# A change to a kernel

A Trainium2 kernel in raw Bass. Each change is traced through the code before it is run; then its result is given, and at the end why.

## The inputs

From the reference program:

~~~python
kernel_name = 'mk_adaln_ffn_d1_seqx_r8_d5fad7'
~~~

The reference program's inputs, by name, type and shape:

~~~text
x: float32 [16, 128, 128]
cond_64: float32 [16, 64]
mask_BxS_bf1: bool [16, 128]
L0_cond_g_norm: float32 [128]
L0_cond_Wq: float32 [128, 1024]
L0_cond_Wkv: float32 [128, 128]
L0_cond_q_scale: float32 [64]
L0_cond_k_scale: float32 [64]
L0_cond_null_attn_bias: float32 [16]
L0_cond_w0: float32 [1, 128]
L0_cond_b0: float32 [128]
L0_cond_g0: float32 [128]
L0_cond_w1: float32 [128, 128]
L0_cond_b1: float32 [128]
L0_cond_g1: float32 [128]
L0_cond_w2: float32 [128, 16]
L0_cond_b2: float32 [16]
L0_cond_Wout: float32 [1024, 128]
L0_cond_g_out: float32 [128]
L0_ffn_sg: float32 [352, 128]
L0_ffn_su: float32 [352, 128]
L0_ffn_sd: float32 [128, 352]
L0_ffn_rg: float32 [7, 352, 128]
L0_ffn_ru: float32 [7, 352, 128]
L0_ffn_rd: float32 [7, 128, 352]
L0_ffn_wr: float32 [7, 128]
L0_ffn_rb: float32 [7]
~~~

## The kernel

This version passes the check below. Parts that the changes do not touch are left out, as marked.

~~~python
from contextlib import ExitStack
import concourse.bass as bass
from concourse import mybir
ALU = mybir.AluOpType
ACT = mybir.ActivationFunctionType
AX_X = mybir.AxisListType.X
F32 = mybir.dt.float32
F32R = mybir.dt.float32r
I32 = mybir.dt.int32
U32 = mybir.dt.uint32
P = 128
NEG = -1e30
EPS = 1e-5
NORM_GUARD_SQ = 1e-24
RSQRT_MAGIC = float(0x5F3759DF)
def need(eng, sem, value):
    if not isinstance(value, int) or value > 0:
        eng.wait_ge(sem, value)
def adaln_ffn_kernel(nc: bass.Bass, x, cond, mask, g_norm, wq, wkv, q_scale, k_scale, null_bias, w0, b0, g0,
                     w1, b1, g1, w2, b2, wout, g_out, shared_gate, shared_up, shared_down, routed_gate, routed_up, routed_down, router_w, router_bias, out):
    NB, S, D = x.shape
    H = null_bias.shape[0]
    DH = cond.shape[1]
    HD = H * DH
    NE, I, _ = routed_gate.shape
    assert S == P and D == P and 2 * DH == P
    SCALE = 8.0
    KEYS = S + 1
    VW = DH + 1
    HC = 4
    NCH = H // HC
    QT = HD // P
    HALF = QT // 2
    STAGES = 4
    Y_FIRST = NB - STAGES
    PEEL = 4
    CHAIN = 11
    SMALL_DMAS, MLP_DMAS, EXPERT_DMAS = 4, 12, 5
    NULL_ROWS = 5 * H
    ICH = 3
    IC = -(-I // ICH)
    E = NE + 1
    EARLY = 4
    TOP = 2
    ROUTED = (TOP * NB * S + NE * (P - 1)) // P
    TILES = NB + ROUTED
    SHARE_AT, DEST_AT, ROW = D, D + 1, D + 2
    NOWHERE = 1 << 20
    RING = 4
    LAPS = (TILES - NB - RING) // RING
    ctx = ExitStack()
    with ctx:
        def sb(name, shape, dt=F32):
            return ctx.enter_context(nc.sbuf_tensor(name, shape, dt))
        def sem(name):
            return ctx.enter_context(nc.semaphore(name))
        def shared(tile, at, *shape, parts=P):
            n = 1
            for k in shape:
                n *= k
            dims = " ".join(f"d{k}" for k in range(len(shape)))
            return tile[0:parts, at:at + n].rearrange(f"p ({dims}) -> p {dims}", **{f"d{k}": v for k, v in enumerate(shape)})
        bank = [ctx.enter_context(nc.psum_tensor(f"bank{i}", [P, 512], F32)) for i in range(8)]
        bias_dram = nc.dram_tensor("bias_rows", (H, P, 2 * P), F32, kind="Internal").ap()
        sent_dram = nc.dram_tensor("sent_rows", (ROUTED * P, ROW), F32, kind="Internal").ap()
        result_dram = nc.dram_tensor("result_rows", (TOP * NB * S, D), F32, kind="Internal").ap()
# ... lines 67 to 73 left out
        gcol = sb("gcol", [P, 1])
        kq = sb("kq", [P, 3, DH])
        stat = sb("stat", [P, 8, 32])
        kraw = sb("kraw", [P, NB + 1, DH])
        KB = sb("KB", [P, NB, 2, KEYS])
        V1 = sb("V1", [P, NB, VW])
        NV = sb("NV", [NULL_ROWS, H, VW], F32R)
        bias = sb("bias", [P, H, KEYS])
        biasm_space = sb("biasm_space", [P, 2 * H * KEYS])
        BIASM_FREE = 2 * ICH * IC + 2 * ICH * P
        biasm = shared(biasm_space, 0, 2, H, KEYS)
        kdup = shared(biasm_space, 0, NB + 1, 2, DH)
        madd = sb("madd", [P, NB, KEYS])
        b2r = sb("b2r", [P, H])
        nullb = sb("nullb", [P, H])
        w2_sb = sb("w2_sb", [P, H])
        pos = sb("pos", [P, 1])
        bst = sb("bst", [P, 6])
        bmv = sb("bmv", [P, 2])
        brs = sb("brs", [P, 4])
        hrev = sb("hrev", [P, H])
        hrevT = sb("hrevT", [H, 2 * P])
        q_space = sb("q_space", [P, 2 * QT * P])
        qT = shared(q_space, 0, 2, QT * P)
        mlp_w = shared(q_space, 0, 1, P)
        mlp_r = shared(q_space, P, 5, P)
        hA = shared(q_space, 6 * P, P)
        hB = shared(q_space, 7 * P, P)
        sq = sb("sq", [P, QT * P])
        mask_u8 = sq[:, 0:NB * S // 4].bitcast(mask.dtype).rearrange("p (b s) -> p b s", b=NB)
        hsel = sb("hsel", [P, QT, H])
        rn = sb("rn", [P, 2, H])
        norm_in = sb("norm_in", [P, 2, 32])
        p_space = sb("p_space", [P, 2 * H * KEYS])
        Pb = shared(p_space, 0, 2, H, KEYS)
        squares = shared(p_space, 0, NB, D)
        ksq = shared(p_space, H * KEYS, NB + 1, DH)
        null_v = shared(biasm_space, (NB + 1) * 2 * DH, H, VW, parts=NULL_ROWS)
        mx = sb("mx", [P, 2, H])
        pT = sb("pT", [P, 2, HC * P])
        pnT = sb("pnT", [NULL_ROWS, P], F32R)
        pn3 = sb("pn3", [P, NULL_ROWS // H, H], F32R)
        inv_den = sb("inv_den", [P, HC])
        o_space = sb("o_space", [P, 2 * HD])
        o_sb = shared(o_space, 0, 2, HD)
        draw = shared(o_space, 0, 2, ICH * IC)
        oT_space = sb("oT_space", [P, 2 * QT * P])
        oT = shared(oT_space, 0, 2, QT * P)
        graw = shared(oT_space, 0, 2, 2, ICH, D, parts=IC)
        y_sb = xn
        y_squares = xnT[:, :].rearrange("p (b d) -> p b d", b=NB)
        send = (shared(p_space, 0, NB, ROW), shared(biasm_space, BIASM_FREE, NB, ROW))
        GH = sb("GH", [P, E, 2, I], F32R)
        GL = sb("GL", [P, E, 2, I], F32R)
        DT = sb("DT", [IC, E, ICH, D])
        YT = xnT
        yh = sb("yh", [P, 2, P], F32R)
        yl = sb("yl", [P, 2, P], F32R)
        act_sb = shared(sq, 0, 2, I)
        h_sb = shared(biasm_space, 0, 2, ICH * IC)
        hT = shared(biasm_space, 2 * ICH * IC, 2, ICH * P, parts=IC)
# ... lines 135 to 142 left out
        PAD = NB // 2
        EPAD = 4
        L = shared(o_space, 0, NB, NE)
# ... lines 146 to 159 left out
        before = shared(q_space, 2 * P, P)
        ones = shared(q_space, 3 * P, P)
        tile_float = shared(q_space, 4 * P + RING * ROW + 2 * ROUTED, ROUTED)
        TABLE = -(-ROUTED // RING) * RING + 2 * RING
# ... lines 164 to 170 left out
        gor = sb("gor", [P, D])
        dma_x, dma_wq, dma_small, dma_mask, dma_mlp, dma_wo, dma_wr = (sem(n) for n in (
            "dma_x", "dma_wq", "dma_small", "dma_mask", "dma_mlp", "dma_wo", "dma_wr"))
        dma_expert = [sem(f"dma_expert{i}") for i in range(2)]
        bias_stored, bias_loaded, out_stored = sem("bias_stored"), sem("bias_loaded"), sem("out_stored")
        const_made, pool_step, dve_step, act_step, pe_step = (sem(n) for n in (
            "const_made", "pool_step", "dve_step", "act_step", "pe_step"))
        mask_made, null_made, null_split, pn_high, pn_split = (sem(n) for n in (
            "mask_made", "null_made", "null_split", "pn_high", "pn_split"))
        expert_turned, expert_high, expert_low, expert_down = (sem(n) for n in (
            "expert_turned", "expert_high", "expert_low", "expert_down"))
        q_made, q_kept, q_squared, sumsq_made, rnorm_step, rnorm_made = (sem(n) for n in (
            "q_made", "q_kept", "q_squared", "sumsq_made", "rnorm_step", "rnorm_made"))
        biasm_made, scored, biased, maxed, shifted, exped = (sem(n) for n in (
            "biasm_made", "scored", "biased", "maxed", "shifted", "exped"))
        p_turned, p_kept, pn_turned, pn_kept, mixed, den_made, o_kept = (sem(n) for n in (
            "p_turned", "p_kept", "pn_turned", "pn_kept", "mixed", "den_made", "o_kept"))
        o_turned, oT_kept, y_made, y_kept = (sem(n) for n in ("o_turned", "oT_kept", "y_made", "y_kept"))
        yh_made, yl_made, gate_made, up_made, silu_made, h_made, h_turned, hT_kept, down_made, down_kept, fin_made = (
            sem(n) for n in ("yh_made", "yl_made", "gate_made", "up_made", "silu_made", "h_made", "h_turned",
                             "hT_kept", "down_made", "down_kept", "fin_made"))
        (rows_filled, rows_sent, sort_consts, load_made, ranks_made, table_made, row_index_made, send0_made, send1_made,
         tile_turned, dest_kept) = (sem(n) for n in (
             "rows_filled rows_sent sort_consts load_made ranks_made table_made row_index_made send0_made send1_made "
             "tile_turned dest_kept").split())
        rows_loaded = [sem(f"rows_loaded{m}") for m in range(RING)]
        result_sent = [sem(f"result_sent{m}") for m in range(RING)]
        result_loaded = [sem(f"result_loaded{g}") for g in range(NB // 4)]
        (mlp_normed, mlp_active, mlp_turned, mlp_kept, mlp_made, hrev_made, w_scaled, x_centred, x_squared, x_normed,
         x_turned, xT_kept, kv_made, k_kept, k_squared, k_normed, k_turned, kT_kept, kT_odd_kept, y_centred, y_squared, y_normed,
         y_turned, yT_kept, router_turned, router_kept, logits_made, gap_made, gap_exped) = (sem(n) for n in (
             "mlp_normed mlp_active mlp_turned mlp_kept mlp_made hrev_made w_scaled x_centred x_squared x_normed "
             "x_turned xT_kept kv_made k_kept k_squared k_normed k_turned kT_kept kT_odd_kept y_centred y_squared y_normed "
             "y_turned yT_kept router_turned router_kept logits_made gap_made gap_exped").split())
        block = ctx.enter_context(nc.Block())
        def spread(ap, n):
            return ap.unsqueeze(2).to_broadcast([ap.shape[0], ap.shape[1], n])
        def row(v, n=P):
            return bass.AP(v.tensor, v.offset, [[0, n], [1, v.shape[-1]]])
        def run_steps(eng, step):
            for t in range(PEEL):
                step(t, t % 2, lambda k, t=t: 0 <= t - k < NB)
            with eng.Fori(0, (NB - PEEL) // 2) as i:
                for p in range(2):
                    step(2 * i + (PEEL + p), p, lambda k: True)
            for t in range(NB, NB + STAGES):
                step(t, t % 2, lambda k, t=t: 0 <= t - k < NB)
        def turned_bank(t, c):
            return (5, 0, 1, 2)[c] if isinstance(t, int) and t == NB + 1 else 5
        def run_tiles(eng, step):
            def single(u):
                step(u, u % RING, u // RING, lambda k: None if not 0 <= u - k < TILES else
                     "shared" if u - k < NB else "routed")
            for u in range(RING):
# ... lines 225 to 235 left out
        def load_expert(sp, e, p):
            full = (ICH - 1) * IC
            if isinstance(e, int) and e == 0:
                ups, down = (shared_gate, shared_up), shared_down
            else:
                ups = tuple(w[bass.ds(e - 1, 1), :, :].rearrange("a i d -> (a i) d") for w in (routed_gate, routed_up))
                down = routed_down[bass.ds(e - 1, 1), :, :].rearrange("a h i -> (a h) i")
            for k, src in enumerate(ups):
                sp.dma_start(graw[:, p, k, 0:ICH - 1, :],
                             src[0:full, :].rearrange("(c p) d -> p c d", p=IC)).then_inc(dma_expert[p], 16)
                sp.dma_start(graw[0:I - full, p, k, ICH - 1, :], src[full:I, :]).then_inc(dma_expert[p], 16)
            sp.dma_start(draw[:, p, 0:I], down).then_inc(dma_expert[p], 16)
        @block.sync
        def _(sp):
# ... lines 250 to 254 left out
            sp.dma_start(kq[:, 1, :], row(k_scale)).then_inc(dma_small, 16)
            sp.dma_start(kraw[:, NB, :], row(cond[0, :])).then_inc(dma_small, 16)
            sp.dma_start(null_v[:, :, 0:DH], bass.AP(cond.tensor, cond[1, :].offset,
                                                     [[0, NULL_ROWS], [0, H], [1, DH]])).then_inc(dma_small, 16)
            for e in range(E):
                need(sp, expert_turned, 3 * (e - 1))
                load_expert(sp, e, e % 2)
            sp.wait_ge(const_made, 19)
            sp.dma_start(sent_dram.rearrange("(t p) c -> p t c", p=P),
                         fill_row[:, :].unsqueeze(1).to_broadcast([P, ROUTED, ROW])).then_inc(rows_filled, 16)
            def load_rows(r, m):
                sp.dma_start(rows_in[:, m, :], sent_dram[bass.ds(r * P, P), :]).then_inc(rows_loaded[m], 16)
# ... lines 267 to 286 left out
                             xs[:, 4 * g:4 * g + 4, :]).then_inc(out_stored, 16)
            sp.wait_ge(out_stored, 16 * (NB // 4))
        @block.gpsimd
        def _(pool):
            done = 0
            def own(ins):
                nonlocal done
                done += 1
                ins.then_inc(pool_step, 1)
                pool.wait_ge(pool_step, done)
            own(nc.gpsimd.memset(ident[:, :], 0.0))
            nc.gpsimd.affine_select(out=ident[:, :], in_=ident[:, :], compare_op=ALU.not_equal, fill=1.0, base=0,
                                    pattern=[[-1, P]], channel_multiplier=1).then_inc(const_made, 1)
            own(nc.gpsimd.memset(hsel[:, :, :], 1.0))
            own(nc.gpsimd.affine_select(out=hsel[:, :, :], in_=hsel[:, :, :], compare_op=ALU.is_ge, fill=0.0, base=0,
                                        pattern=[[2 * DH, QT], [-DH, H]], channel_multiplier=1))
            nc.gpsimd.affine_select(out=hsel[:, :, :], in_=hsel[:, :, :], compare_op=ALU.is_ge, fill=0.0, base=DH - 1,
                                    pattern=[[-2 * DH, QT], [DH, H]], channel_multiplier=-1).then_inc(const_made, 1)
            nc.gpsimd.iota(pos[:, :], pattern=[[0, 1]], base=P - 1, channel_multiplier=-1,
                           allow_small_or_imprecise_dtypes=True).then_inc(const_made, 1)
            nc.gpsimd.iota(iota7[:, :], pattern=[[1, NE]], base=0, channel_multiplier=0,
                           allow_small_or_imprecise_dtypes=True).then_inc(const_made, 1)
            nc.gpsimd.memset(V1[:, :, DH:VW], 1.0).then_inc(const_made, 1)
            nc.gpsimd.memset(draw[:, :, I:ICH * IC], 0.0).then_inc(const_made, 1)
            nc.gpsimd.memset(KB[:, :, :, :], 0.0).then_inc(const_made, 1)
            nc.gpsimd.memset(hrevT[:, P:2 * P], NEG).then_inc(const_made, 1)
            nc.gpsimd.memset(fill_row[:, 0:DEST_AT], 0.0).then_inc(const_made, 1)
            nc.gpsimd.memset(madd[:, :, S:KEYS], 0.0).then_inc(const_made, 1)
            nc.gpsimd.memset(null_v[:, :, DH:VW], 1.0).then_inc(const_made, 1)
            nc.gpsimd.memset(NV[:, :, :].bitcast(F32), 0.0).then_inc(const_made, 1)
            nc.gpsimd.memset(pn3[:, :, :].bitcast(F32), 0.0).then_inc(const_made, 1)
            nc.gpsimd.memset(fill_row[:, DEST_AT:ROW].bitcast(I32), NOWHERE).then_inc(const_made, 1)
            nc.gpsimd.iota(iota_tile[:, :], pattern=[[1, ROUTED]], base=0, channel_multiplier=0,
                           allow_small_or_imprecise_dtypes=True).then_inc(const_made, 1)
            nc.gpsimd.iota(dest[:, :, :], pattern=[[NB * S, TOP], [S, NB]], base=0, channel_multiplier=1).then_inc(const_made, 1)
            nc.gpsimd.memset(row_index[:, :, :], 0).then_inc(const_made, 1)
            nc.gpsimd.memset(dest_ring[:, :], 0).then_inc(const_made, 1)
            nc.gpsimd.memset(tile_expert[:, :], 1).then_inc(const_made, 1)
            pool.wait_ge(dma_wq, 48)
            nc.gpsimd.tensor_scalar(wkv_sb[:, :], wkv_sb[:, :], gcol[:, 0:1], None, ALU.mult).then_inc(w_scaled, 1)
            nc.gpsimd.tensor_scalar(wq_sb[:, :], wq_sb[:, :], gcol[:, 0:1], None, ALU.mult).then_inc(w_scaled, 1)
            pool.wait_ge(w_scaled, 2)
            pool.wait_ge(dma_small, 16 * SMALL_DMAS)
            pool.wait_ge(const_made, 19)
            for at in (0, 2 * H, 4 * H):
                rows = slice(at, at + H)
                nc.gpsimd.affine_select(out=null_v[rows, :, :], in_=null_v[rows, :, :], compare_op=ALU.is_equal, fill=0.0,
                                        base=0, pattern=[[-1, H], [0, VW]], channel_multiplier=1).then_inc(null_made, 1)
            pool.wait_ge(hrev_made, 1)
            pool.dma_start(bias_dram, hrevT[:, :].unsqueeze(1).to_broadcast([H, P, 2 * P])).then_inc(bias_stored, 16)
# ... lines 337 to 342 left out
            pool.wait_ge(dma_mlp, 16 * MLP_DMAS)
            def step(t, p, on):
                for c in range(NCH):
                    heads = slice(c * HC, (c + 1) * HC)
                    if on(1):
                        pool.wait_ge(maxed, NCH * (t - 1) + c + 1)
                        v = Pb[:, 1 - p, heads, :]
                        nc.gpsimd.tensor_tensor(v, v, spread(mx[:, 1 - p, heads], KEYS),
                                                ALU.subtract).then_inc(shifted, 1)
                    if on(0):
                        nc.gpsimd.tensor_tensor(biasm[:, p, heads, :], bias[:, heads, :],
                                                madd[:, bass.ds(t, 1), :].to_broadcast([P, HC, KEYS]),
                                                ALU.add).then_inc(biasm_made, 1)
# ... lines 356 to 361 left out
            nc.gpsimd.affine_select(out=before[:, :], in_=ones[:, :], compare_op=ALU.is_gt, fill=0.0, base=0,
                                    pattern=[[1, P]], channel_multiplier=-1).then_inc(sort_consts, 1)
            pool.wait_ge(sort_consts, 4)
            pool.wait_ge(y_normed, 2)
# ... lines 366 to 368 left out
            for k, made in ((0, send0_made), (1, send1_made)):
                pool.wait_ge(made, 3)
                for b in range(NB):
                    nc.gpsimd.indirect_dma_start(
                        out=sent_dram[:, :], out_offset=bass.IndirectOffsetOnAxis(ap=row_index[:, k, b:b + 1], axis=0),
                        in_=send[k][:, b, :], in_offset=None).then_inc(rows_sent, 16)
            def send_result(r, m):
                pool.wait_ge(down_kept, r + (NB + 1))
                nc.gpsimd.indirect_dma_start(
                    out=result_dram[:, :], out_offset=bass.IndirectOffsetOnAxis(ap=dest_ring[:, m:m + 1], axis=0),
                    in_=result[:, m, :], in_offset=None, bounds_check=TOP * NB * S - 1,
                    oob_is_err=False).then_inc(result_sent[m], 16)
            for r in range(ROUTED):
                send_result(r, r % RING)
        def keep_expert(act, e):
            for k in range(2):
                act.wait_ge(expert_turned, 3 * e + k + 1)
                nc.scalar.activation(GH[:, bass.ds(e, 1), k, :].rearrange("p a i -> p (a i)"), bank[5 + k][:, 0:I],
                                     ACT.Copy).then_inc(expert_high, 1)
            act.wait_ge(expert_turned, 3 * e + 3)
            nc.scalar.activation(DT[:, bass.ds(e, 1), :, :].rearrange("p a c d -> p (a c d)"),
                                 bank[5][0:IC, 0:ICH * P], ACT.Copy).then_inc(expert_down, 1)
        @block.scalar
        def _(act):
# ... lines 393 to 408 left out
            for g in range(NB // 4):
                act.wait_ge(x_turned, g + 1)
                nc.scalar.activation(xnT[:, g * 512:(g + 1) * 512], bank[g % 4][:, :], ACT.Copy).then_inc(xT_kept, 1)
            act.wait_ge(mlp_normed, 2)
            nc.scalar.activation(hA[:, :], hA[:, :], ACT.Silu).then_inc(mlp_active, 1)
            act.wait_ge(k_kept, 4)
            act.wait_ge(dma_small, 16 * SMALL_DMAS)
            nc.scalar.activation(ksq[:, :, :], kraw[:, :, :], ACT.Square).then_inc(k_squared, 1)
            keep_expert(act, 0)
            for g in range(1, NB // 4, 2):
# ... lines 419 to 426 left out
            def square_y(k):
                b = slice(0, Y_FIRST) if k == 0 else slice(Y_FIRST, NB)
                act.wait_ge(y_centred, k + 1)
                nc.scalar.activation(y_squares[:, b, :], y_sb[:, b, :], ACT.Square).then_inc(y_squared, 1)
            def step(t, p, on):
                q = 1 - p
                def keep_q(c):
                    if on(0):
                        half = slice(c * HALF * P, (c + 1) * HALF * P)
                        act.wait_ge(q_made, 2 * t + c + 1)
                        need(act, scored, NCH * (t - 1))
                        nc.scalar.activation(qT[:, p, half], bank[4][:, :], ACT.Copy).then_inc(q_kept, 1)
                        act.wait_ge(q_kept, 2 * t + c + 1)
                        need(act, sumsq_made, t)
                        nc.scalar.activation(sq[:, half], qT[:, p, half], ACT.Square).then_inc(q_squared, 1)
                def exp(c, back=1):
                    if on(back):
                        act.wait_ge(shifted, NCH * (t - back) + c + 1)
                        v = Pb[:, q if back == 1 else p, c * HC:(c + 1) * HC, :]
                        nc.scalar.activation(v, v, ACT.Exp).then_inc(exped, 1)
                def prepare(k):
                    if isinstance(t, int) and t < 2:
                        keep_expert(act, EARLY + 2 * t + k)
                def keep_pn():
                    if on(2):
                        act.wait_ge(pn_turned, t - 1)
                        need(act, mixed, NCH * (t - 2))
                        nc.scalar.activation(pnT[:, :], bank[7][0:NULL_ROWS, 0:P], ACT.Copy).then_inc(pn_kept, 1)
                def keep_pT(c):
                    if on(2):
                        n = NCH * (t - 2) + c
                        act.wait_ge(p_turned, n + 1)
                        need(act, mixed, n - 1)
                        nc.scalar.activation(pT[:, c % 2, :], bank[turned_bank(t, c)][:, :], ACT.Copy).then_inc(p_kept, 1)
                def keep_oT(c):
                    if on(3):
                        act.wait_ge(o_turned, 2 * (t - 3) + c + 1)
                        need(act, y_made, t - 3)
                        nc.scalar.activation(oT[:, q, c * HALF * P:(c + 1) * HALF * P], bank[4][:, :],
                                             ACT.Copy).then_inc(oT_kept, 1)
                exp(3, back=2)
                keep_q(0)
                keep_pn()
                keep_pT(0)
                prepare(0)
                keep_q(1)
                exp(0)
                keep_pT(1)
                exp(1)
                keep_pT(2)
                keep_oT(0)
                keep_pT(3)
                exp(2)
                keep_oT(1)
                prepare(1)
                if isinstance(t, int) and t == NB + 1:
                    square_y(0)
            run_steps(act, step)
            square_y(1)
            for g in range(NB // 4):
                act.wait_ge(y_turned, g + 1)
                nc.scalar.activation(YT[:, g * 512:(g + 1) * 512], bank[g % 4][:, :], ACT.Copy).then_inc(yT_kept, 1)
            act.wait_ge(y_normed, 2)
            nc.scalar.activation(send[1][:, :, 0:D], y_sb[:, :, :], ACT.Copy).then_inc(send1_made, 1)
            act.wait_ge(gap_made, 1)
            nc.scalar.activation(share[:, 1, :], share[:, 3, :], ACT.Exp).then_inc(gap_exped, 1)
            def step(u, m, lap, kind):
                if kind(3):
# ... lines 495 to 497 left out
                    nc.scalar.activation(hT[:, (m - 3) % 2, :], bank[4 + (m - 3) % 2][0:IC, 0:ICH * P],
                                         ACT.Copy).then_inc(hT_kept, 1)
                if kind(0):
                    need(act, up_made, u - 1)
                    if kind(0) == "shared":
                        src = YT[:, bass.ds(u * P, P)]
                    else:
                        act.wait_ge(tile_turned, u - (NB - 1))
                        src = bank[6][:, 0:P]
                    nc.scalar.activation(yh[:, m % 2, :], src, ACT.Copy).then_inc(yh_made, 1)
                if kind(1):
                    n = u - 1
# ... lines 510 to 514 left out
        def _(dve):
            done = 0
            def own(ins):
                nonlocal done
                done += 1
                ins.then_inc(dve_step, 1)
                dve.wait_ge(dve_step, done)
            def rsqrt(y, v, tmp, own):
                own(nc.vector.tensor_scalar(tmp.bitcast(I32), v.bitcast(I32), 1, None, ALU.logical_shift_right))
                own(nc.vector.tensor_scalar(y.bitcast(I32), tmp.bitcast(I32), -1.0, RSQRT_MAGIC, ALU.mult, ALU.add))
                for k in range(3):
                    own(nc.vector.tensor_tensor(tmp, y, y, ALU.mult))
                    own(nc.vector.scalar_tensor_tensor(tmp, tmp, -0.5, v, ALU.mult, ALU.mult))
                    last = nc.vector.scalar_tensor_tensor(y, tmp, 1.5, y, ALU.add, ALU.mult)
                    if k < 2:
                        own(last)
                return last
            def low_expert(e):
                for k in range(2):
                    dve.wait_ge(expert_high, 2 * e + k + 1)
                    nc.vector.tensor_tensor(GL[:, bass.ds(e, 1), k, :].rearrange("p a i -> p (a i)"),
                                            bank[5 + k][:, 0:I],
                                            GH[:, bass.ds(e, 1), k, :].rearrange("p a i -> p (a i)").bitcast(F32),
                                            ALU.subtract).then_inc(expert_low, 1)
            dve.wait_ge(dma_mask, 16)
            nc.vector.tensor_scalar(madd[:, :, 0:S], mask_u8[:, :, :], 1.0, -NEG, ALU.subtract, ALU.mult).then_inc(mask_made, 1)
            def layer_norm_small(g):
                own(nc.vector.bn_stats(bst[:, :], hA[:, :]))
                own(nc.vector.bn_aggr(bmv[:, :], bst[:, :]))
                own(nc.vector.tensor_scalar(brs[:, 0:1], bmv[:, 1:2], EPS, None, ALU.add))
                own(rsqrt(brs[:, 1:2], brs[:, 0:1], brs[:, 2:3], own))
                own(nc.vector.tensor_scalar(hA[:, :], hA[:, :], bmv[:, 0:1], brs[:, 1:2], ALU.subtract, ALU.mult))
                nc.vector.tensor_tensor(hA[:, :], hA[:, :], mlp_r[:, g, :], ALU.mult).then_inc(mlp_normed, 1)
# ... lines 548 to 556 left out
            dve.wait_ge(dma_mlp, 16 * MLP_DMAS)
            dve.wait_ge(const_made, 19)
            own(nc.vector.scalar_tensor_tensor(hA[:, :], mlp_r[:, 4, :], pos[:, 0:1], mlp_r[:, 0, :], ALU.mult, ALU.add))
            layer_norm_small(1)
# ... lines 561 to 570 left out
            for g in range(NB // 4):
                dve.wait_ge(kv_made, g + 1)
                kv = bank[g % 4][:, :].rearrange("p (b n) -> p b n", b=4)
                nc.vector.tensor_copy(kraw[:, 4 * g:4 * g + 4, :], kv[:, :, 0:DH])
                nc.vector.tensor_copy(V1[:, 4 * g:4 * g + 4, 0:DH], kv[:, :, DH:2 * DH]).then_inc(k_kept, 1)
            dve.wait_ge(mlp_turned, 2)
            nc.vector.tensor_copy(hB[:, :], bank[7][:, 0:P]).then_inc(mlp_kept, 1)
# ... lines 578 to 614 left out
            def y_part(k):
                return slice(0, Y_FIRST) if k == 0 else slice(Y_FIRST, NB)
            def centre_y(k):
                b = y_part(k)
                dve.wait_ge(y_kept, b.stop)
                own(nc.vector.tensor_reduce(ma[:, b], y_sb[:, b, :], AX_X, ALU.add))
                own(nc.vector.tensor_scalar(ma[:, b], ma[:, b], 1.0 / D, None, ALU.mult))
                nc.vector.tensor_tensor(y_sb[:, b, :], y_sb[:, b, :], spread(ma[:, b], D), ALU.subtract).then_inc(y_centred, 1)
            def scale_y(k):
                b = y_part(k)
                dve.wait_ge(y_squared, k + 1)
                own(nc.vector.tensor_reduce(va[:, b], y_squares[:, b, :], AX_X, ALU.add))
                own(nc.vector.tensor_scalar(va[:, b], va[:, b], 1.0 / D, EPS, ALU.mult, ALU.add))
                own(rsqrt(ra[:, b], va[:, b], ta[:, b], own))
                own(nc.vector.tensor_tensor(y_sb[:, b, :], y_sb[:, b, :], spread(ra[:, b], D), ALU.mult))
            def gain_y(k):
                b = y_part(k)
                nc.vector.tensor_tensor(y_sb[:, b, :], y_sb[:, b, :], gor[:, :].unsqueeze(1).to_broadcast([P, b.stop - b.start, D]),
                                        ALU.mult).then_inc(y_normed, 1)
            def step(t, p, on):
                q = 1 - p
                def scores(c):
                    if on(1):
                        n = NCH * (t - 1) + c
                        dve.wait_ge(scored, n + 1)
                        dve.wait_ge(biasm_made, n + 1)
                        if c == 0:
                            dve.wait_ge(rnorm_made, t)
                            need(dve, p_turned, NCH * (t - 2))
                            need(dve, pn_split, t - 2)
                            need(dve, shifted, NCH * (t - 2))
                        for k in range(HC):
                            h = c * HC + k
                            src = bank[2 * (c % 2) + k // 2][:, (k % 2) * KEYS:(k % 2 + 1) * KEYS]
                            last = nc.vector.scalar_tensor_tensor(Pb[:, q, h, :], src, rn[:, q, h:h + 1],
                                                                  biasm[:, q, h, :], ALU.mult, ALU.add)
                        last.then_inc(biased, 1)
                        dve.wait_ge(biased, n + 1)
                        nc.vector.tensor_reduce(mx[:, q, c * HC:(c + 1) * HC], Pb[:, q, c * HC:(c + 1) * HC, :],
                                                AX_X, ALU.max).then_inc(maxed, 1)
                def prepare(k):
                    if isinstance(t, int) and t < 2:
                        low_expert(EARLY + 2 * t + k)
                def split_pn():
                    if on(2):
                        dve.wait_ge(exped, NCH * (t - 1))
                        need(dve, pn_turned, t - 2)
                        nc.vector.tensor_copy(pn3[:, 0, :], Pb[:, p, :, S]).then_inc(pn_high, 1)
                        dve.wait_ge(pn_high, t - 1)
                        nc.vector.tensor_copy(pn3[:, 2, :], pn3[:, 0, :].bitcast(F32))
                        nc.vector.tensor_tensor(pn3[:, 4, :], Pb[:, p, :, S], pn3[:, 0, :].bitcast(F32),
                                                ALU.subtract).then_inc(pn_split, 1)
                def keep_o(c):
                    if on(2):
                        n = NCH * (t - 2) + c
                        dve.wait_ge(mixed, n + 1)
                        av = bank[6][:, 0:HC * VW].rearrange("p (h d) -> p h d", h=HC)
                        need(dve, o_kept, n)
                        nc.vector.reciprocal(inv_den[:, :], av[:, :, DH]).then_inc(den_made, 1)
                        dve.wait_ge(den_made, n + 1)
                        if isinstance(t, int) and t == 2:
                            dve.wait_ge(expert_turned, 3 * E)
                        if c == 0:
                            need(dve, o_turned, 2 * (t - 3))
                        nc.vector.tensor_tensor(o_sb[:, p, c * HC * DH:(c + 1) * HC * DH].rearrange("p (h d) -> p h d", h=HC),
                                                av[:, :, 0:DH], spread(inv_den[:, :], DH), ALU.mult).then_inc(o_kept, 1)
                def keep_y():
                    if on(4):
                        dve.wait_ge(y_made, t - 3)
                        nc.vector.tensor_copy(y_sb[:, bass.ds(t - 4, 1), :].rearrange("p a d -> p (a d)"),
                                              bank[7][:, 0:D]).then_inc(y_kept, 1)
                def norms():
                    if on(0):
                        links = 0
                        def link(ins):
                            nonlocal links
                            links += 1
                            ins.then_inc(rnorm_step, 1)
                            dve.wait_ge(rnorm_step, CHAIN * t + links)
                        dve.wait_ge(sumsq_made, t + 1)
                        link(nc.vector.tensor_scalar(norm_in[:, 0, 0:H], bank[7][:, 0:H], NORM_GUARD_SQ, None, ALU.max))
                        rsqrt(rn[:, p, :], norm_in[:, 0, 0:H], norm_in[:, 1, 0:H], link).then_inc(rnorm_made, 1)
                        assert links == CHAIN
                split_pn()
                if isinstance(t, int) and t == NB + 1:
                    centre_y(0)
                elif isinstance(t, int) and t == NB + 2:
                    scale_y(0)
                scores(0)
                scores(1)
                prepare(0)
                keep_o(0)
                keep_y()
                keep_o(1)
                scores(2)
                norms()
                keep_o(2)
                scores(3)
                keep_o(3)
                prepare(1)
                if isinstance(t, int) and t == NB + 2:
                    gain_y(0)
            run_steps(dve, step)
            centre_y(1)
            scale_y(1)
            gain_y(1)
            dve.wait_ge(router_turned, 1)
            nc.vector.tensor_copy(router_wT[:, 0:NE], bank[4][:, 0:NE]).then_inc(router_kept, 1)
            for k in range(TOP):
                nc.vector.tensor_copy(send[k][:, :, DEST_AT].bitcast(I32), dest[:, k, :]).then_inc((send0_made, send1_made)[k], 1)
            dve.wait_ge(logits_made, 1)
            own(nc.vector.tensor_tensor(L[:, :, :], bank[5][:, 0:NB * NE].rearrange("p (b e) -> p b e", b=NB),
                                        rbr[:, :].unsqueeze(1).to_broadcast([P, NB, NE]), ALU.add))
            for k in range(TOP):
                own(nc.vector.tensor_reduce(best[:, k, :], L[:, :, :], AX_X, ALU.max))
                own(nc.vector.tensor_tensor(equal[:, :, :], L[:, :, :], spread(best[:, k, :], NE), ALU.is_equal))
                own(nc.vector.scalar_tensor_tensor(equal[:, :, :], equal[:, :, :], -float(NE),
# ... lines 732 to 776 left out
            own(nc.vector.tensor_reduce(tile_float[:, :], passed[:, :, :], AX_X, ALU.add))
            nc.vector.tensor_scalar(tile_expert[:, RING:RING + ROUTED], tile_float[:, :], 1.0, None, ALU.add).then_inc(table_made, 1)
            own(nc.vector.memset(h_sb[:, :, I:ICH * IC], 0.0))
            def step(u, m, lap, kind):
# ... lines 781 to 824 left out
        def _(pe):
            def turn(out, in_):
                n = in_.shape[0]
                return nc.tensor.transpose(out, in_, ident[0:n, 0:n])
            def mm(out, a, b, start, stop):
                return nc.tensor.matmul(out, a, b, start=start, stop=stop, skip_group_check=True)
            def bias_layer(k, w):
                pe.wait_ge(mlp_active, k + 1)
                turn(bank[7][:, 0:P], hA[:, :]).then_inc(mlp_turned, 1)
                pe.wait_ge(mlp_kept, k + 1)
                mm(bank[7][:, 0:w.shape[1]], hB[:, :], w, True, True).then_inc(mlp_made, 1)
            pe.wait_ge(const_made, 19)
            pe.wait_ge(dma_mlp, 16 * MLP_DMAS)
            def expert(n):
                p, first = n % 2, n == 0
                pe.wait_ge(dma_expert[p], 16 * EXPERT_DMAS * (n // 2 + 1))
                for k in range(2):
                    if not first:
                        pe.wait_ge(expert_low, 2 * (n - 1) + k + 1)
                        pe.wait_ge(expert_down, n)
                    for c in range(ICH):
                        w = min(IC, I - c * IC)
                        last = turn(bank[5 + k][:, c * IC:c * IC + w], graw[0:w, p, k, c, :])
                    last.then_inc(expert_turned, 1)
                pe.wait_ge(expert_low, 2 * n + 1)
                for c in range(ICH):
                    last = turn(bank[5][0:IC, c * P:(c + 1) * P], draw[:, p, c * IC:(c + 1) * IC])
# ... lines 852 to 866 left out
            pe.wait_ge(mlp_kept, 3)
            turn(bank[7][0:H, 0:P], hrev[:, :]).then_inc(mlp_turned, 1)
            expert(0)
            pe.wait_ge(k_normed, 1)
# ... lines 871 to 882 left out
            def step(t, p, on):
# ... lines 884 to 886 left out
                def scores(c):
                    if on(1):
                        n = NCH * (t - 1) + c
                        pe.wait_ge(q_kept, 2 * t)
                        need(pe, biased, n - 1)
                        for k in range(2):
                            tile = 2 * c + k
                            last = mm(bank[2 * (c % 2) + k][:, 0:2 * KEYS], qT[:, q, tile * P:(tile + 1) * P],
                                      KB[:, bass.ds(t - 1, 1), :, :].rearrange("p a k n -> p (a k n)"), True, True)
                        last.then_inc(scored, 1)
                def queries(c):
                    if on(0):
                        if c == 0:
                            need(pe, oT_kept, 2 * (t - 3))
                        else:
                            pe.wait_ge(q_kept, 2 * t + 1)
                        for k in range(HALF):
                            tile = c * HALF + k
                            last = mm(bank[4][:, k * P:(k + 1) * P], wq_sb[:, tile * P:(tile + 1) * P],
                                      xnT[:, bass.ds(t * P, P)], True, True)
                        last.then_inc(q_made, 1)
                def prepare(k):
                    if isinstance(t, int) and t < 2:
                        expert(EARLY + 2 * t + k)
                def turn_pn():
                    if on(2):
                        pe.wait_ge(pn_split, t - 1)
                        need(pe, rnorm_made, min(t, NB) if isinstance(t, int) else t)
                        turn(bank[7][0:NULL_ROWS, 0:P], pn3[:, :, :].rearrange("p a h -> p (a h)").bitcast(F32)).then_inc(pn_turned, 1)
                def turn_p(c):
                    if on(2):
                        n = NCH * (t - 2) + c
                        pe.wait_ge(exped, n + 1)
                        at = turned_bank(t, c)
                        if at == 5:
                            need(pe, p_kept, n)
                        for k in range(HC):
                            last = turn(bank[at][:, k * P:(k + 1) * P], Pb[:, p, c * HC + k, 0:S])
                        last.then_inc(p_turned, 1)
                def mix(c):
                    if on(2):
                        n = NCH * (t - 2) + c
                        pe.wait_ge(p_kept, n + 1)
                        pe.wait_ge(pn_kept, t - 1)
                        need(pe, o_kept, n)
                        mm(bank[6][:, 0:HC * VW], pnT[:, :],
                           NV[:, c * HC:(c + 1) * HC, :].rearrange("p h d -> p (h d)"), True, False)
                        for k in range(HC):
                            last = mm(bank[6][:, k * VW:(k + 1) * VW], pT[:, c % 2, k * P:(k + 1) * P],
                                      V1[:, bass.ds(t - 2, 1), :].rearrange("p a d -> p (a d)"), False, k == HC - 1)
                        last.then_inc(mixed, 1)
                def project():
                    if on(4):
                        if not isinstance(t, int) or t - 2 < NB:
                            pe.wait_ge(pn_kept, t - 1)
                        pe.wait_ge(oT_kept, 2 * (t - 3))
                        for k in range(QT):
                            last = mm(bank[7][:, 0:D], oT[:, p, k * P:(k + 1) * P], wo_sb[:, k, :], k == 0, k == QT - 1)
                        last.then_inc(y_made, 1)
                def sum_squares():
                    if on(0):
                        pe.wait_ge(q_squared, 2 * t + 2)
                        need(pe, y_kept, t - 3)
                        if not isinstance(t, int) or t >= 2:
                            pe.wait_ge(pn_kept, t - 1)
                        for k in range(QT):
                            last = mm(bank[7][:, 0:H], sq[:, k * P:(k + 1) * P], hsel[:, k, :], k == 0, k == QT - 1)
                        last.then_inc(sumsq_made, 1)
                def turn_o(c):
                    if on(3):
                        if c == 0:
                            pe.wait_ge(o_kept, NCH * (t - 2))
                            pe.wait_ge(q_kept, 2 * t + 2 if not isinstance(t, int) or t < NB else 2 * NB)
                        need(pe, oT_kept, 2 * (t - 3) + c)
                        for k in range(HALF):
                            tile = c * HALF + k
                            last = turn(bank[4][:, k * P:(k + 1) * P], o_sb[:, q, tile * P:(tile + 1) * P])
                        last.then_inc(o_turned, 1)
                if isinstance(t, int) and t == NB + 1:
                    for c in range(NCH - 1):
                        turn_p(c)
                    turn_pn()
                    turn_p(NCH - 1)
                    mix(0)
                    mix(1)
                    project()
                    turn_o(0)
                    mix(2)
                    mix(3)
                    turn_o(1)
                    return
                scores(0)
                queries(0)
                turn_pn()
                turn_p(0)
                scores(1)
                prepare(0)
                queries(1)
                mix(0)
                turn_p(1)
                project()
                mix(1)
                scores(2)
                turn_p(2)
                sum_squares()
                mix(2)
                turn_o(0)
                turn_p(3)
                scores(3)
                mix(3)
                turn_o(1)
                prepare(1)
            run_steps(pe, step)
            turn(bank[4][:, 0:NE], router_sb[:, :]).then_inc(router_turned, 1)
            for b in range(NB):
                pe.wait_ge(y_normed, 1 if b < Y_FIRST else 2)
                last = turn(bank[b // 4][:, (b % 4) * P:(b % 4 + 1) * P], y_sb[:, b, :])
                if b % 4 == 3:
                    last.then_inc(y_turned, 1)
            pe.wait_ge(router_kept, 1)
            for b in range(NB):
                if b % 4 == 0:
                    pe.wait_ge(yT_kept, b // 4 + 1)
                last = mm(bank[5][:, b * NE:(b + 1) * NE], YT[:, b * P:(b + 1) * P], router_wT[:, 0:NE], True, True)
            last.then_inc(logits_made, 1)
            pe.wait_ge(load_made, 1)
            pe.wait_ge(sort_consts, 4)
            load_flat = load[:, :, :].rearrange("p b e -> p (b e)")
            mm(bank[6][:, 0:NB * NE], before[:, :], load_flat, True, True)
            mm(bank[7][:, 0:NB * NE], ones[:, :], load_flat, True, True).then_inc(ranks_made, 1)
            expert_of = {}
            expert_regs = [pe.alloc_register(f"expert_reg{k}") for k in range(2 * RING)]
            def step(u, m, lap, kind):
                if m == 0 and (not isinstance(u, int) or u >= NB) and kind(0) != "shared":
                    pe.load(expert_regs, tile_expert[0:1, bass.ds(u - NB, 2 * RING)])
                    for at in range(-3, RING - 1):
                        expert_of[at] = pe.snap(expert_regs[at + RING], min_val=1, max_val=NE)
                if kind(0) == "routed":
                    r = u - NB
                    pe.wait_ge(rows_loaded[m], 16 * (lap - NB // RING + 1))
                    pe.wait_ge(yl_made, u)
                    turn(bank[6][:, 0:P], rows_in[:, m, 0:D]).then_inc(tile_turned, 1)
                if kind(1):
                    n, q = u - 1, (m - 1) % 2
# ... lines 1031 to 1033 left out
                    for k, made in ((0, gate_made), (1, up_made)):
# ... lines 1035 to 1037 left out
                        mm(o, yh[:, q, :], low, False, False)
                        mm(o, yl[:, q, :], high, False, True).then_inc(made, 1)
                if kind(3):
                    n, q = u - 3, (m - 3) % 2
# ... lines 1042 to 1057 left out
_INS = ['x', 'cond_64', 'mask_BxS_bf1', 'L0_cond_g_norm', 'L0_cond_Wq', 'L0_cond_Wkv', 'L0_cond_q_scale',
# ... lines 1059 to 1061 left out
_OUTS = [((16, 128, 128), 'float32')]
def kernel(**inputs):
# ... lines 1064 to 1069 left out
    for name in _INS:
        a = _np.ascontiguousarray(inputs[name])
        arrays[f"in_{name}_dram"] = a
        args.append(nc.dram_tensor(f"in_{name}_dram", a.shape, _mybir.dt.from_np(a.dtype), kind="ExternalInput").ap())
    for i, (shape, dtype) in enumerate(_OUTS):
        dt = _mybir.dt.from_np(_np.dtype(dtype))
        args.append(nc.dram_tensor(f"out_{i}_dram", shape, dt, kind="ExternalOutput").ap())
# ... lines 1077 to 1081 left out
~~~

## The check

Each version is built for the chip and then run in the instruction-level simulator with its race detector on. The run must end, and the outputs must be finite and agree with the reference within bounds. A version can fail by a data race, a semaphore race, a deadlock, NaN or inf, wrong values, a read of memory that it has not written, or a refusal by the build. The simulator fills memory that was never written with NaN and refuses most reads of bytes that still belong to an earlier tile.

## Change 1, to the kernel above

~~~diff
--- before.py
+++ after.py
@@ -32,6 +32,7 @@
     QT = HD // P
     HALF = QT // 2
     STAGES = 4
+    GROUPS = 4
     Y_FIRST = NB - STAGES
     PEEL = 4
     CHAIN = 11
@@ -101,7 +102,8 @@
         hB = shared(q_space, 7 * P, P)
         sq = sb("sq", [P, QT * P])
         mask_u8 = sq[:, 0:NB * S // 4].bitcast(mask.dtype).rearrange("p (b s) -> p b s", b=NB)
-        hsel = sb("hsel", [P, QT, H])
+        hsel = sb("hsel", [P, QT // GROUPS, P // GROUPS])
+        sums_sb = kraw[:, 0:2, :].rearrange("p a d -> p (a d)")
         rn = sb("rn", [P, 2, H])
         norm_in = sb("norm_in", [P, 2, 32])
         p_space = sb("p_space", [P, 2 * H * KEYS])
@@ -189,6 +191,7 @@
         yh_made, yl_made, gate_made, up_made, silu_made, h_made, h_turned, hT_kept, down_made, down_kept, fin_made = (
             sem(n) for n in ("yh_made", "yl_made", "gate_made", "up_made", "silu_made", "h_made", "h_turned",
                              "hT_kept", "down_made", "down_kept", "fin_made"))
+        sums_kept, sums_turned = sem("sums_kept"), sem("sums_turned")
         (rows_filled, rows_sent, sort_consts, load_made, ranks_made, table_made, row_index_made, send0_made, send1_made,
          tile_turned, dest_kept) = (sem(n) for n in (
              "rows_filled rows_sent sort_consts load_made ranks_made table_made row_index_made send0_made send1_made "
@@ -299,9 +302,9 @@
                                     pattern=[[-1, P]], channel_multiplier=1).then_inc(const_made, 1)
             own(nc.gpsimd.memset(hsel[:, :, :], 1.0))
             own(nc.gpsimd.affine_select(out=hsel[:, :, :], in_=hsel[:, :, :], compare_op=ALU.is_ge, fill=0.0, base=0,
-                                        pattern=[[2 * DH, QT], [-DH, H]], channel_multiplier=1))
+                                        pattern=[[2 * DH, QT // GROUPS], [-DH, P // GROUPS]], channel_multiplier=1))
             nc.gpsimd.affine_select(out=hsel[:, :, :], in_=hsel[:, :, :], compare_op=ALU.is_ge, fill=0.0, base=DH - 1,
-                                    pattern=[[-2 * DH, QT], [DH, H]], channel_multiplier=-1).then_inc(const_made, 1)
+                                    pattern=[[-2 * DH, QT // GROUPS], [DH, P // GROUPS]], channel_multiplier=-1).then_inc(const_made, 1)
             nc.gpsimd.iota(pos[:, :], pattern=[[0, 1]], base=P - 1, channel_multiplier=-1,
                            allow_small_or_imprecise_dtypes=True).then_inc(const_made, 1)
             nc.gpsimd.iota(iota7[:, :], pattern=[[1, NE]], base=0, channel_multiplier=0,
@@ -458,6 +461,10 @@
                         act.wait_ge(p_turned, n + 1)
                         need(act, mixed, n - 1)
                         nc.scalar.activation(pT[:, c % 2, :], bank[turned_bank(t, c)][:, :], ACT.Copy).then_inc(p_kept, 1)
+                def keep_sums():
+                    if on(0):
+                        act.wait_ge(sumsq_made, t + 1)
+                        nc.scalar.activation(sums_sb[:, :], bank[7][:, 0:P], ACT.Copy).then_inc(sums_kept, 1)
                 def keep_oT(c):
                     if on(3):
                         act.wait_ge(o_turned, 2 * (t - 3) + c + 1)
@@ -466,14 +473,15 @@
                                              ACT.Copy).then_inc(oT_kept, 1)
                 exp(3, back=2)
                 keep_q(0)
+                keep_pT(0)
                 keep_pn()
-                keep_pT(0)
                 prepare(0)
                 keep_q(1)
                 exp(0)
                 keep_pT(1)
                 exp(1)
                 keep_pT(2)
+                keep_sums()
                 keep_oT(0)
                 keep_pT(3)
                 exp(2)
@@ -691,8 +699,10 @@
                             links += 1
                             ins.then_inc(rnorm_step, 1)
                             dve.wait_ge(rnorm_step, CHAIN * t + links)
-                        dve.wait_ge(sumsq_made, t + 1)
-                        link(nc.vector.tensor_scalar(norm_in[:, 0, 0:H], bank[7][:, 0:H], NORM_GUARD_SQ, None, ALU.max))
+                        dve.wait_ge(sums_turned, t + 1)
+                        sums = bank[7][:, P:2 * P].rearrange("p (j m) -> p j m", j=GROUPS)[:, :, 0:H // GROUPS]
+                        link(nc.vector.tensor_scalar(norm_in[:, 0, 0:H].rearrange("p (i j r) -> p i j r", j=GROUPS, r=2),
+                                                     sums.rearrange("p j (i r) -> p i j r", r=2), NORM_GUARD_SQ, None, ALU.max))
                         rsqrt(rn[:, p, :], norm_in[:, 0, 0:H], norm_in[:, 1, 0:H], link).then_inc(rnorm_made, 1)
                         assert links == CHAIN
                 split_pn()
@@ -707,8 +717,8 @@
                 keep_y()
                 keep_o(1)
                 scores(2)
+                keep_o(2)
                 norms()
-                keep_o(2)
                 scores(3)
                 keep_o(3)
                 prepare(1)
@@ -950,8 +960,14 @@
                         if not isinstance(t, int) or t >= 2:
                             pe.wait_ge(pn_kept, t - 1)
                         for k in range(QT):
-                            last = mm(bank[7][:, 0:H], sq[:, k * P:(k + 1) * P], hsel[:, k, :], k == 0, k == QT - 1)
+                            i, j = divmod(k, GROUPS)
+                            last = mm(bank[7][j * (P // GROUPS):(j + 1) * (P // GROUPS), 0:P], hsel[:, i, :],
+                                      sq[:, k * P:(k + 1) * P], i == 0, k >= QT - GROUPS)
                         last.then_inc(sumsq_made, 1)
+                def turn_sums():
+                    if on(0):
+                        pe.wait_ge(sums_kept, t + 1)
+                        turn(bank[7][:, P:2 * P], sums_sb[:, :]).then_inc(sums_turned, 1)
                 def turn_o(c):
                     if on(3):
                         if c == 0:
@@ -977,9 +993,9 @@
                     return
                 scores(0)
                 queries(0)
-                turn_pn()
                 turn_p(0)
                 scores(1)
+                turn_pn()
                 prepare(0)
                 queries(1)
                 mix(0)
@@ -991,6 +1007,7 @@
                 sum_squares()
                 mix(2)
                 turn_o(0)
+                turn_sums()
                 turn_p(3)
                 scores(3)
                 mix(3)
~~~

### Trace

**Step 1. The diff, in order.**
- `GROUPS = 4` is new.
- `hsel` goes from `[P, QT, H]` to `[P, QT // GROUPS, P // GROUPS]`. `sums_sb` is a view of `kraw[:, 0:2, :]`.
- Semaphores `sums_kept` and `sums_turned` are new.
- The two `affine_select` patterns of `hsel` take the new shape.
- ACT gets `keep_sums` after `keep_pT(2)`, reading bank 7. `keep_pT(0)` now comes before `keep_pn()`.
- DVE `norms` waits `sums_turned` and reads bank 7 columns 128..255. `keep_o(2)` now comes before `norms()`.
- PE `sum_squares` swaps operands and writes four partition blocks of bank 7. `turn_sums` is added after `turn_o(0)`. `turn_pn` moves after `scores(1)`.

**Step 2. Sizes.** `keep_q` copies a half of HALF*P columns from a 512-column bank, so HALF=4, QT=8, HD=1024. DH=64 gives H=16 and NCH=4. The output shape gives NB=16. `hsel` is [128, 2, 32], which is 64 floats where 128 stood. `sums_sb` is 2*64=128 floats, [128,128], F32. No space is added.

**Step 3. Does `hsel` select the right heads?** The first select keeps 128i - 64m + p >= 0, the second keeps 63 - 128i + 64m - p >= 0. Together m = 2i + p//64. For i=0 the ones sit in columns 0 and 1, for i=1 in columns 2 and 3. Columns 4..31 are zero, not unwritten, since `memset` covers the whole tile first. The chain is `own`, `own`, then `const_made`, so the count of 19 is unchanged.

**Step 4. Matmul shapes and result.** k=0 has i=0, j=0: `hsel[:, 0, :]` [128,32] is stationary and `sq` tile 0 [128,128] is moving, giving bank 7 partitions 0..31, columns 0..127. k=3 goes to partitions 96..127. k=5 has i=1, j=1: partitions 32..63, rows 2 and 3 of the block. Tile k holds heads 2k and 2k+1 = 8i+2j+r, which land at partition 32j+2i+r. Each output is a 32-partition column tile starting at 0, 32, 64 or 96, the positions which the Trainium skill's "TensorE: Matmul & The Clock Gate" lists. Both operands are plain F32 with K=128, so there is one row tile only.

**Step 5. Do four open groups in one bank destroy each other?** k=0..3 start, k=4..7 accumulate. The start of k=1 falls while group 0 is open. By the skill's "PSUM — Partial Sum Buffer", a start clears bits over the bank in only the quadrants written, and groups in different quadrants are independent. Group j owns quadrant j, so k=4 still finds its bits set. Stops are k>=4, one per group. No partial sum is lost.

**Step 6. The transpose and the DVE view.** `turn(bank[7][:, P:2 * P], sums_sb[:, :])` puts sum (query, 32j+2i+r) at column 128+32j+2i+r. All inputs are finite: rows 4..31 of each block are zero sums. The view takes 4 of 32 columns per j, splits them into i=2, r=2, and orders i,j,r. The output view is 8i+2j+r, the head number. Both are [128,2,4,2]. DVE has one PSUM input and writes SBUF, which is legal. Links: 1 plus 10 from `rsqrt` = 11 = CHAIN.

**Step 7. Is `kraw` free at the first `keep_sums`?** `ksq` reads it on ACT itself, earlier in order. DVE reads it for the normalised keys in left-out lines. `keep_sums` at t=0 waits `sumsq_made` >= 1, which PE signals after `pe.wait_ge(k_normed, 1)`. The exact reads before `k_normed` are left out. On what is printed, the write follows them. The null key row `kraw[:, NB, :]` is not touched.

**Step 8. Can `sums_sb` be overwritten while PE reads it?** ACT at t+1 waits `sumsq_made` >= t+2, signalled by `sum_squares(t+1)`, which sits behind `turn_sums(t)` on PE. The skill states that matmuls complete in program order. ACT's write to PE's read is ordered by `sums_kept` >= t+1.

**Step 9. Bank 7 through a middle step, t=6.** `turn_pn` waits `rnorm_made` >= 6, so `norms(5)` has read columns 128..255 and `keep_y(5)` lies before it. `keep_pn` reads; `project` waits `pn_kept` >= 5. `keep_y(6)` makes `y_kept`=3; `sum_squares` waits `y_kept` >= 3. `keep_sums` waits `sumsq_made` >= 7; `turn_sums` waits `sums_kept` >= 7; `norms` waits `sums_turned` >= 7. No two engines share the bank in time. Between, PE writes only banks 6 and 4.

**Step 10. Bank 7 at t=1, where `turn_pn` is off.** What keeps `sum_squares(1)` from `norms(0)`'s read? PE `scores(2)` has n=2 and needs `biased` >= 1; DVE gives that in `scores(0)` of step 1, after `dve.wait_ge(rnorm_made, t)` with t=1. `scores(2)` precedes `sum_squares` on PE, which closes it. At t=0, earlier users of bank 7 are partly left out.

**Step 11. Do the new waits form a cycle?** At t=6, `turn_sums` needs `keep_sums`. ACT before it needs `keep_pT(2)` (PE `turn_p(2)`, earlier), `exp(1)` (`shifted`, from DVE `scores(1)` and Pool), and `sumsq_made` (earlier on PE). `sum_squares` needs `keep_y`, which DVE reaches after `keep_o(0)` on `mix(0)`. DVE `norms` needs `scores(2)` and `keep_o(2)` first; those need PE `scores(2)` and `mix(2)`, both before `turn_sums`. `mix(2)` needs `p_kept` of chunk 2, which ACT issues before `keep_sums`. `turn_o(0)` needs `o_kept` from the previous step and `q_kept` 14, from `keep_q(1)`. Later, `keep_oT(0)` needs `turn_o(0)`, already before `turn_sums`. No edge points backward.

**Step 12. The swaps.** PE now does `turn_p(0)`, `scores(1)`, `turn_pn`; ACT does `keep_pT(0)`, `keep_pn`. `turn_p(0)` needs `exped` chunk 0 and `p_kept` n, both from earlier ACT work. `scores(1)` needs `biased` for the previous step's chunks only. `keep_pn` needs `mixed` of step t-1, done earlier. `mix(0)` waits on both `p_kept` and `pn_kept`, so their order is free. `pT` slot 0 is held by `mixed` n-1.

**Step 13. The ends.** At t=0 and 1, `prepare(1)` follows `turn_sums` and `norms` on each engine, and `expert` uses banks 5 and 6. At t=16, `on(0)` is false, so all new calls are off together. At t=17 PE takes its own branch: `turn_p(0)`..`turn_p(2)`, `turn_pn`. Bank 0 for `turn_p(1)` was read by DVE `scores(2)` at t=16. `mix(3)` at t=16 waited for `keep_o(2)`, which is still behind `scores(2)`. The moved `norms` leaves that chain intact. Sixteen increments per new semaphore match sixteen waits.

**Step 14. Weighing.** No fault follows from the printed lines. The riskiest new access is the ACT write into `kraw` at t=0, closed by `act.wait_ge(sumsq_made, t + 1)` behind PE's `k_normed` wait. Next is the interleaved accumulation in bank 7, closed by one quadrant per group. Remaining doubt lies in the left-out `kraw` reads and the builder's handling of the partition-96 output. The forecast is a pass.

Verdict before the run: it passes the check (chance of passing: 84 in 100).

### Result

The version failed with a data race.

~~~text
PsumBankConflict: PSUM bank conflict (core 0): Activation READ(bank5) and the earlier PE WRITE(bank5) both use PSUM bank 5, partitions 0-31, and nothing orders them: the earlier instruction is PE instruction #178 and engine Activation is only synchronized with PE instructions through #168.
Prior Instruction I-2944 :  PE Matmult out=[dt.float32@bank5_set+384:[[512, 128], [1, 128]]] in=[dt.float32@ident_set:[[128, 128], [1, 128]], dt.float32@p_space_set+387:[[4128, 128], [1, 128]]] start_tensor_calc=True stop_tensor_calc=True is_transpose=True tile_size=(128, 128) tile_position=(0, 0)  update:S[p_turned]++1
Current Instruction I-734 : ACT Activation wait:S[expert_turned]>=24 out=[dt.float32@DT_set+2688:[[3072, 118], [1, 384]]] in=[dt.float32@bank5_set:[[512, 118], [1, 384]], 0, 1, 0] func=ActivationFunctionType.Copy  update:S[expert_down]++1
~~~

## Trying a fix

Activation's read waits `expert_turned` >= 24 and fills `DT`: the down copy of expert 7, `prepare(1)` at t=1. PE #178 writes bank 5 at +384 from `p_space` +387 = 3*129: the last transpose of `turn_p(0)` at t=2. It waits only `exped` >= 1, given by `exp(0)` at t=1, before that copy; `need(pe, p_kept, 0)` waits for nothing. Earlier, `turn_pn` came first: its `pn_split` >= 1 follows DVE's `exped` >= 4, from `exp(3, back=2)` at t=2, behind the copy. Moving `turn_pn` after `scores(1)` removed this cover. The repair must order `turn_p(0)` after the eighth `expert_down`; a direct wait keeps the swap. Bank 6 is still covered: `mix(0)` waits `pn_kept`, behind DVE's `low_expert(7)`.

~~~diff
--- before.py
+++ after.py
@@ -928,4 +928,6 @@
                         n = NCH * (t - 2) + c
                         pe.wait_ge(exped, n + 1)
+                        if c == 0 and isinstance(t, int) and t == 2:
+                            pe.wait_ge(expert_down, E)
                         at = turned_bank(t, c)
                         if at == 5:
~~~

`expert_down` rises once per expert, and the message's 24 makes expert 7 the last, so E = 8 is its final count. The wait puts the bank 5 write behind Activation's copy. That copy needs only PE work of step 1 or earlier, so no cycle arises. From t=3 `p_kept` guards bank 5. The remaining risk is another ordering lost by the swaps in later steps; bank 7, `pT` and the turned banks at t=17 appear covered. Chance of passing: 87 in 100.

The patched version passed the check.

The pass confirms that the one wait closes the race and that no other fault shows in this check; the patched version was not run on a chip. It cures the fault and keeps every line of the change. `turn_p(0)` at t=2 can no longer start before the last copy into `DT`; that overlap was the fault itself. Putting `turn_pn` back before `turn_p(0)` is the other place, at the price of that swap.

## Why change 1 failed

Two engines that use one bank and quadrant must be ordered, by a direct wait or through a chain. Here the chain ran through another instruction's wait. The PSUM page of the Trainium skill reports that such overlap raises `PSUM_COLLISION` and spoils reads on trn2. The transposes can also overwrite the down weights before they are copied, so a chip could be harmed (not run).

The trace in hindsight. Step 12 went wrong. It said "`turn_p(0)` needs `exped` chunk 0 and `p_kept` n, both from earlier ACT work". At t=2 `need` skips the zero, and the `exped` work is earlier than `prepare(1)`, so it says nothing of it.

The step judged the moved `turn_pn` by its own operands. It never asked what its `pn_split` wait had been holding back for the instructions behind it.

Step 13 came close with "`expert` uses banks 5 and 6", but did not follow bank 5 to its next writer. That `prepare(1)` follows the new calls says nothing of what comes after `prepare(1)`. Step 14 was therefore wrong to say "No fault follows from the printed lines": every line that decides this race is printed.

Step 9 ran only t=6, where no expert is being prepared. Listing the ACT order at t=1, `exp(0)` to `prepare(1)`, beside the PE waits at t=2 would have shown the gap.

To carry over. When an instruction with a wait is moved later on its queue, list what that wait guarded for the instructions that now precede it. Do this above all on the first trip where a `need` with value 0 emits nothing and a prologue still uses the same bank.
